# A change to a kernel

A Trainium2 kernel in raw Bass. Each change is traced through the code before it is run; then its result is given, and at the end why.

## The inputs

From the reference program:

~~~python
kernel_name = 'mk_macaron_d1_jaxref_r8_ca2da3'
_drawn_inputs = setup_inputs
def setup_inputs(seed: int=0):
    np.random.seed(seed)
    _w = jnp.asarray
    def _L0_attn_setup():
        import jax, jax.numpy as jnp
        import numpy as np
        HEADS = 16
        def _split_heads(t, h):
            b, y, hd = t.shape
            d = hd // h
            return t.reshape(b, y, h, d).transpose(0, 2, 1, 3).reshape(b * h, y, d)
        def _merge_heads(t, b, h):
            bh, y, d = t.shape
            return t.reshape(b, h, y, d).transpose(0, 2, 1, 3).reshape(b, y, h * d)
        key = jax.random.key(seed)
        ks = jax.random.split(key, 5)
        B, S, D = (8, 512, 128)
        scale = 1.0 / np.sqrt(D)
        x = jax.random.normal(ks[0], (B, S, D), dtype=jnp.float32)
        Wq = jax.random.normal(ks[1], (D, D), dtype=jnp.float32) * scale
        Wk = jax.random.normal(ks[2], (D, D), dtype=jnp.float32) * scale
        Wv = jax.random.normal(ks[3], (D, D), dtype=jnp.float32) * scale
        Wo = jax.random.normal(ks[4], (D, D), dtype=jnp.float32) * scale
        return {'x': x, 'Wq': Wq, 'Wk': Wk, 'Wv': Wv, 'Wo': Wo}
    _L0_attn_in = _L0_attn_setup()
    def _L0_ffn_setup():
        import jax, jax.numpy as jnp
        import numpy as np
        B, S, DIM = (4, 256, 128)
        E, K, HID = (8, 2, 512)
        key = jax.random.key(seed)
        ks = jax.random.split(key, 8)
        init = lambda k, sh: jax.random.normal(k, sh, jnp.float32) * 0.02
        return {'x': jax.random.normal(ks[0], (B, S, DIM), jnp.float32), 'gate_w': init(ks[1], (DIM, E)), 'gate_b': jnp.zeros((E,), jnp.float32), 'w1': init(ks[2], (E, DIM, HID)), 'b1': jnp.zeros((E, HID), jnp.float32), 'w2': init(ks[3], (E, HID, DIM)), 'b2': jnp.zeros((E, DIM), jnp.float32), 'ws1': init(ks[4], (DIM, HID)), 'bs1': jnp.zeros((HID,), jnp.float32), 'ws2': init(ks[5], (HID, DIM)), 'bs2': jnp.zeros((DIM,), jnp.float32)}
    _L0_ffn_in = _L0_ffn_setup()
    _d = {'L0_attn_x': _L0_attn_in['x'], 'L0_attn_Wq': _L0_attn_in['Wq'], 'L0_attn_Wk': _L0_attn_in['Wk'], 'L0_attn_Wv': _L0_attn_in['Wv'], 'L0_attn_Wo': _L0_attn_in['Wo'], 'L0_ffn_gate_w': _L0_ffn_in['gate_w'], 'L0_ffn_gate_b': _L0_ffn_in['gate_b'], 'L0_ffn_w1': _L0_ffn_in['w1'], 'L0_ffn_b1': _L0_ffn_in['b1'], 'L0_ffn_w2': _L0_ffn_in['w2'], 'L0_ffn_b2': _L0_ffn_in['b2'], 'L0_ffn_ws1': _L0_ffn_in['ws1'], 'L0_ffn_bs1': _L0_ffn_in['bs1'], 'L0_ffn_ws2': _L0_ffn_in['ws2'], 'L0_ffn_bs2': _L0_ffn_in['bs2']}
    _x0 = _d['L0_attn_x']
    _d['L0_attn_x'] = jax.random.normal(jax.random.fold_in(jax.random.key(seed), 1), (32, 256, 128), dtype=_x0.dtype)
    del _x0
    return _d
def setup_inputs(seed=0):
    import zlib
    import numpy as np
    out = dict(_drawn_inputs(seed))
    spreads = {'L0_ffn_gate_b': (0.0, 0.1),
     'L0_ffn_b1': (0.0, 0.416),
     'L0_ffn_b2': (0.0, 0.1),
     'L0_ffn_bs1': (0.0, 0.317),
     'L0_ffn_bs2': (0.0, 0.1)}
    factors = {}
    for name, (base, spread) in spreads.items():
        noise = np.random.default_rng([zlib.crc32(name.encode()), seed]).standard_normal(out[name].shape)
        drawn = base * np.exp(spread * noise) if base else spread * noise
        out[name] = jnp.asarray(drawn.astype(out[name].dtype))
    for name, factor in factors.items():
        out[name] = (out[name] * factor).astype(out[name].dtype)
    return out
~~~

## The kernel

This version passes the check below. Parts that the changes do not touch are left out, as marked.

~~~python
from contextlib import ExitStack
import numpy as np
import concourse.bass as bass
from concourse import mybir
F32 = mybir.dt.float32
BF16 = mybir.dt.bfloat16
I32 = mybir.dt.int32
ALU = mybir.AluOpType
ACT = mybir.ActivationFunctionType
AX = mybir.AxisListType
P = 128
HEAD = 8
EPS = 1e-5
ROOT_SEED = 0x5F3759DF
ROOT_ROUNDS = 3
BIG = 3.0e38
TILES = 8
HALF = TILES // 2
SEQS = TILES // 2
CHUNK = TILES * P
BT = 4
BLOCK = BT * P
UNIT = P
PAIR = 2 * UNIT
PAIRS = BLOCK // PAIR
UNITS = BLOCK // UNIT
RING = 4
STAGED = 4
AHEAD = 5
PER_GROUP = 4
GROUPS = ((0, 0, 2), (0, 2, 2), (1, 0, 4), (2, 0, 4), (3, 0, 2), (3, 2, 2))
ORDER = (("S", 0, 0, 8), ("R", 0), ("R", 1), ("R", 2), ("S", 1, 0, 8), ("S", 2, 0, 4), ("R", 3), ("R", 4),
         ("R", 5), ("S", 2, 4, 8), ("S", 3, 0, 8))
START = ((-12, -8, -4, 0), (8, 15, 22, 29), (50, 62, 74, 86), (98, 110, 122, 134), (163, 168, 176, 184), (191, 196, 201, 208))
FIRST_FFN = dict(stats1=-4, norm1=0, turn1=1, split=1, low=1, gate=1, route=2, gate_tanh=2, rank=3, take_ranks=3, slots=4, weights=4,
                 count=5, table=5, share=2)
SECOND_ROUTE = dict(stats1=0, norm1=1, turn1=3, split=3, gate=4, low=5, route=6, gate_tanh=6, rank=7, take_ranks=8, slots=8,
                    weights=9, count=9, table=10, share=6)
MIDDLE = dict(combine0=0, combine1=1, stats0=2, norm0=3, gram=5, ga=6, scores=7, soft1=8, head_tanh=8, turn0a=8, soft2=9, turn0b=9,
              ct=10, weff=11, out=12, att_add=13, stats1=13, norm1=14, turn1=15, split=15, gate=16, low=16, route=17, gate_tanh=18,
              rank=19, take_ranks=20, slots=20, weights=20, count=20, table=20, share=17)
LAST = dict(combine0=0, combine1=1)
PLANS = (FIRST_FFN, SECOND_ROUTE, MIDDLE, MIDDLE, LAST, LAST)
EXPERT_AT = (-12, -7, -5, -3, -1, 2, 4, 6, 8)
BIAS_AT = -10
STORE_AT = ((178, 186, 202, 204), (206, 210, 214, 220))
SENDS = (("f", 0, 0), ("f", 0, 1), ("f", 0, 2), ("f", 0, 3), ("f", 1, 0), ("f", 1, 1), ("f", 1, 2),
         ("f", 1, 3), ("g", 2, 0), ("g", 2, 1), ("g", 2, 2), ("f", 2, 0), ("g", 2, 3), ("f", 2, 1),
         ("f", 2, 2), ("g", 3, 0), ("f", 2, 3), ("g", 3, 1), ("g", 3, 2), ("f", 3, 0), ("g", 3, 3),
         ("f", 3, 1), ("f", 3, 2), ("f", 3, 3), ("g", 4, 0), ("g", 4, 1), ("g", 4, 2), ("g", 4, 3),
         ("g", 5, 0), ("g", 5, 1), ("g", 5, 2), ("g", 5, 3))
def macaron_block(nc, x, wq, wk, wv, wo, gate_w, gate_b, w1, b1, w2, b2, ws1, bs1, ws2, bs2, out):
    batch, seq, dim = x.shape
    experts, _, hidden = w1.shape
    HC = hidden // P
    NX = experts + 1
    SH = experts
    tokens = batch * seq
    chunks = tokens // CHUNK
    assert dim == P and seq == 2 * P and HC == 4 and chunks == 2 * PER_GROUP
    K2 = 2 * TILES
    HALF_SCALE = float(0.5 / np.sqrt(HEAD))
    group_tokens = [count * CHUNK for _, _, count in GROUPS]
    CAP = [t + UNIT for t in group_tokens]
    RT = [(2 * t - experts) // UNIT + experts for t in group_tokens]
    NB = [-(-r // UNITS) for r in RT]
    ODD_BLOCKS = experts // UNITS
    NP = [b * PAIRS for b in NB]
    LONE = ODD_BLOCKS * UNITS
    ALONE = [(b - ODD_BLOCKS) * PAIRS for b in NB]
    base, first_entry, rows = [], [], 0
    for j in range(len(GROUPS)):
        base.append(rows)
        first_entry.append(sum(ALONE[:j]) + j * LONE)
        rows += experts * CAP[j] + PAIR
    SHARED_ROWS = rows
    XROWS = SHARED_ROWS + 4 * PER_GROUP * CHUNK
    NU = sum(ALONE) + len(GROUPS) * LONE
    NPM = max(NP)
    RTM = NPM + LONE
    BLOCKS = []
    for what in ORDER:
        if what[0] == "S":
            BLOCKS += [("S", what[1], i) for i in range(what[2], what[3])]
        else:
            BLOCKS += [("R", what[1], i) for i in range(NB[what[1]])]
    TOTAL = len(BLOCKS)
    FIRST_STEP = min(min(START[0]) + PLANS[0]["stats1"], -2 * AHEAD) // 2
    LAST_STEP = max(TOTAL, max(STORE_AT[1]) // 2 + 1)
    with ExitStack() as ctx:
        def sb(name, shape, dt=F32):
            return ctx.enter_context(nc.sbuf_tensor(name, shape, dt))
        def sem(name):
            return ctx.enter_context(nc.semaphore(name))
        def psum(name, shape, dt=F32):
            return ctx.enter_context(nc.psum_tensor(name, shape, dt))
        xbuf = nc.dram_tensor("slots_in", [XROWS, 2 * P], BF16, kind="Internal").ap()
        ybuf = [nc.dram_tensor(f"slots_out{j}", [NB[j] * BLOCK, P], F32, kind="Internal").ap() for j in range(len(GROUPS))]
        X = sb("X", [P, chunks * TILES, P])
        w1h = sb("w1h", [P, NX, hidden], BF16)
        w1l = sb("w1l", [P, NX, hidden], BF16)
        w2h = sb("w2h", [P, NX, HC * P], BF16)
        w2l = sb("w2l", [P, NX, HC * P], BF16)
        b1row = sb("b1row", [NX * HC, P])
        b1t = sb("b1t", [P, NX * HC])
        b2x = sb("b2x", [3 * 32, P])
        b2m = sb("b2m", [3 * 32, P])
        b2p = sb("b2p", [3 * 32, 3, P], BF16)
        b2rep = sb("b2rep", [3 * 32, BT, P], BF16)
        sel = sb("sel", [3 * 32, NX, P], BF16)
        wst = sb("wst", [P, STAGED, 2, hidden])
        watt = sb("watt", [P, 4, P])
        wqT = sb("wqT", [P, P])
        wkT = sb("wkT", [P, P])
        woT = sb("woT", [P, P])
        gw = sb("gw", [P, experts])
        gb = sb("gb", [P, experts])
        idf = sb("idf", [P, P])
        onesb = sb("onesb", [P, P], BF16)
        upper = sb("upper", [P, P], BF16)
        mask = sb("mask", [P, P])
        rev = sb("rev", [P, experts])
        ecap = {cap: sb(f"ecap{cap}", [P, experts]) for cap in sorted(set(CAP))}
        tri = sb("tri", [P, experts, experts])
        nidx = sb("nidx", [1, NPM])
        lidx = sb("lidx", [1, LONE])
        second = sb("second", [1, LONE // 2, 2])
        zero = sb("zero", [P, 2, 2 * P], BF16)
        xT = sb("xT", [P, RING, 2, BLOCK], BF16)
        g32 = sb("g32", [P, 2, HC, BLOCK])
# ... lines 131 to 183 left out
        padf = sb("padf", [1, experts])
        padrow = sb("padrow", [1, len(GROUPS), experts], I32)
        cnt_i = sb("cnt_i", [P, experts], I32)
        nb_i = sb("nb_i", [P, 2, experts], I32)
# ... lines 188 to 205 left out
        c0 = psum("c0", [P, HALF, P])
# ... lines 207 to 222 left out
        xn_turned, xnT_ready = sem("xn_turned"), sem("xnT_ready")
# ... lines 224 to 228 left out
        sums_ready, count_done, count_taken = sem("sums_ready"), sem("count_done"), sem("count_taken")
# ... lines 230 to 238 left out
        def feed(L, s):
            return L * PER_GROUP + s
        def pass_no(L, s):
            return (L - 2) * PER_GROUP + s
        def chunk_of(L, s):
            return s + (L % 2) * PER_GROUP
        def group_of(L, s):
            return [j for j, (l, a, count) in enumerate(GROUPS) if l == L and a <= s < a + count][0]
        def closes_group(L, s):
            l, a, count = GROUPS[group_of(L, s)]
            return s == a + count - 1
        def norm_no(L, s, which):
            if L < 2:
                return feed(L, s)
            return 2 * PER_GROUP + 2 * pass_no(L, s) + which
        def due(h):
            found = []
            for L in range(len(PLANS)):
                for s in range(PER_GROUP):
                    names = [name for name, at in PLANS[L].items() if START[L][s] + at == h]
                    if names:
                        found.append((L, s, names))
            return found
        def routed(n):
            return BLOCKS[n][0] == "R"
        def routed_until(n):
            return sum(1 for m in range(n) if routed(m))
        def shared_until(n):
            return n - routed_until(n)
        def opens_group(n):
            return n < TOTAL and routed(n) and BLOCKS[n][2] == 0
        def entries(n):
            _, j, i = BLOCKS[n]
            pure = NB[j] - ODD_BLOCKS
            if i < pure:
                return [first_entry[j] + i * PAIRS + h for h in range(PAIRS)]
            return [first_entry[j] + ALONE[j] + (i - pure) * UNITS + h for h in range(UNITS)]
        def landed(n):
            return sum(16 * (len(entries(m)) if routed(m) else 1) for m in range(n % RING, n + 1, RING))
        def stores_until(r, slot):
            return 16 * len(range(slot, r, RING))
        def wait_apart(eng, sem, value):
            eng.wait_ge(sem, value)
            eng.sem_inc(passed, 1)
        def top_half(values):
            return values.bitcast(BF16).rearrange("p (n h) -> p n h", h=2)[:, :, 1]
        def top_halves(values):
            return values.bitcast(BF16).rearrange("p j (n h) -> p j n h", h=2)[:, :, :, 1]
        def by_tile(rows):
            return rows.rearrange("(t p) d -> p t d", p=P)
        def look_up(eng, table, n, most):
            return nc.values_load(table[0:1, bass.ds(n, 1)], engines=[eng.engine], min_val=0, max_val=most,
                                  skip_runtime_bounds_check_because="the table is built from counts that bound its values")
        def sent(eng, L, s):
            f = feed(L, s)
            eng.wait_ge(scattered[f % 2], 16 * K2 * (f // 2 + 1))
        def shared_kept(eng, L, s):
            f = feed(L, s)
            eng.wait_ge(shared_stored[f % 2], 16 * (f // 2 + 1))
        def rows_free(eng, L, s):
            f = feed(L, s)
            if f >= 2:
                sent(eng, (f - 2) // PER_GROUP, (f - 2) % PER_GROUP)
                shared_kept(eng, (f - 2) // PER_GROUP, (f - 2) % PER_GROUP)
        block = ctx.enter_context(nc.Block())
        @block.sync
        def _(sp):
            def load_x(c):
                sp.dma_start(X[:, c * TILES:(c + 1) * TILES, :].rearrange("p (b j) d -> p b j d", b=SEQS),
                             x_v[c]).then_inc(xload[min(c, PER_GROUP)], 16)
            def load_expert(n):
                e = SH if n == 0 else n - 1
                if n >= STAGED:
                    sp.wait_ge(w_lo, 2 * (n - STAGED + 1))
                sp.dma_start(wst[:, n % STAGED, 0, :], ws1 if e == SH else w1[e]).then_inc(wload[n % STAGED], 16)
                sp.dma_start(wst[:, n % STAGED, 1, :].rearrange("p (j d) -> p j d", j=HC),
                             (ws2 if e == SH else w2[e]).rearrange("(j p) d -> p j d", p=P)).then_inc(wload[n % STAGED], 16)
            def store_shared(L, s):
                f = feed(L, s)
                wait_apart(sp, split_lo, f + 1)
                row = SHARED_ROWS + f * CHUNK
                sp.dma_start(by_tile(xbuf[row:row + CHUNK, :]), xhl[:, f % 2, :, :]).then_inc(shared_stored[f % 2], 16)
            def load_block(n):
                slot = n % RING
                kind, a, i = BLOCKS[n]
                if n >= RING:
                    wait_apart(sp, up_done, HC * (n - RING + 1))
                if kind == "S":
                    assert (a, i // 2) in shared_out
                    shared_kept(sp, a, i // 2)
                    row = SHARED_ROWS + a * PER_GROUP * CHUNK + i * BLOCK
                    sp.dma_start_transpose(xT[:, slot, :, :], xbuf[row:row + BLOCK, :]).then_inc(block_in[slot], 16)
                else:
                    if i == 0:
                        pad_slots(a)
                        l, s0, count = GROUPS[a]
                        for s in range(max(s0, s0 + count - 2), s0 + count):
                            sent(sp, l, s)
                    own = entries(n)
                    span = BLOCK // len(own)
                    for h, at in enumerate(own):
                        row = look_up(sp, rtab, at, XROWS - PAIR)
                        sp.dma_start_transpose(xT[:, slot, :, h * span:(h + 1) * span], xbuf[bass.ds(row, span), :])\
                            .then_inc(block_in[slot], 16)
            def store_block(n):
                r = routed_until(n)
                _, j, i = BLOCKS[n]
                wait_apart(sp, y_ready, r + 1)
                sp.dma_start(by_tile(ybuf[j][i * BLOCK:(i + 1) * BLOCK, :]), yout[:, r % RING, :, :])\
                    .then_inc(y_stored[r % RING], 16)
            def pad_slots(j):
                sp.wait_ge(table_ready, j + 1)
                for e in range(experts):
                    row = look_up(sp, padrow[:, j, :], e, XROWS - PAIR)
                    sp.dma_start(xbuf[bass.ds(row, UNIT), :], zero[:, 0, :])\
                        .then_inc(padded, 16)
                sp.wait_ge(padded, 16 * experts * (j + 1))
            def store_chunk(L, s):
                c = chunk_of(L, s)
                wait_apart(sp, combined, pass_no(L, s) + 1)
                last_add = max(n for n in range(TOTAL) if BLOCKS[n] == ("S", L - 2, 2 * s + 1))
                sp.wait_ge(y_added, shared_until(last_add + 1))
                for b in range(SEQS):
                    src = X[:, bass.ds(c * TILES + 2 * b, 2), :]
                    dst = out[bass.ds(c * SEQS + b, 1)].rearrange("a (p j) d -> (a p) j d", j=2)
                    sp.dma_start(dst, src).then_inc(stored, 16)
            load_x(0)
            sp.dma_start(gw[:, :], gate_w).then_inc(gload, 16)
            sp.dma_start(gb[:, :], gate_b.rearrange("(a e) -> a e", a=1).to_broadcast([P, experts])).then_inc(gload, 16)
            load_x(1)
            load_expert(0)
            sp.wait_ge(b2_zeroed, 1)
            for r in range(0, 3 * 32, 32):
                sp.dma_start(b2x[r:r + experts, :], b2).then_inc(b2_loaded, 16)
                sp.dma_start(b2x[r + experts:r + NX, :], bs2.rearrange("(a d) -> a d", a=1)).then_inc(b2_loaded, 16)
            sp.dma_start(b1row[0:experts * HC, :], b1.rearrange("e (j p) -> (e j) p", p=P)).then_inc(aload, 16)
            sp.dma_start(b1row[experts * HC:NX * HC, :], bs1.rearrange("(j p) -> j p", p=P)).then_inc(aload, 16)
            for n, w in enumerate((wq, wk, wv, wo)):
                sp.dma_start(watt[:, n, :], w).then_inc(aload, 16)
            load_x(2)
            for n in range(1, STAGED):
                load_expert(n)
            shared_out = set()
            def parts(h):
                for L, s, at in due(h):
                    if "share" in at:
                        store_shared(L, s)
                        shared_out.add((L, s))
                        if (L, s) == (0, 0):
                            for c in range(3, chunks):
                                load_x(c)
                            sp.wait_ge(const_ready, 3)
                            for j in range(len(GROUPS)):
                                row = base[j] + experts * CAP[j]
                                sp.dma_start(xbuf[row:row + PAIR, :].rearrange("(p j) d -> p j d", j=2), zero[:, :, :])\
                                    .then_inc(zero_ready, 16)
                for L in (4, 5):
                    for s in range(PER_GROUP):
                        if STORE_AT[L - 4][s] == h:
                            store_chunk(L, s)
                for n in range(STAGED, NX):
                    if EXPERT_AT[n - STAGED] + 1 == h:
                        load_expert(n)
            for n in range(FIRST_STEP, LAST_STEP):
                parts(2 * n)
                if 0 <= n < TOTAL and routed(n) and opens_group(n + AHEAD):
                    store_block(n)
                if 0 <= n + AHEAD < TOTAL:
                    if opens_group(n + AHEAD) and BLOCKS[n + AHEAD][1] == 0:
                        sp.wait_ge(zero_ready, 16 * len(GROUPS))
                    load_block(n + AHEAD)
                if 0 <= n < TOTAL and routed(n) and not opens_group(n + AHEAD):
                    store_block(n)
                parts(2 * n + 1)
            sp.wait_ge(stored, 16 * SEQS * chunks)
            for t in range(RING):
                sp.wait_ge(y_stored[t], stores_until(routed_until(TOTAL), t))
                sp.wait_ge(block_in[t], landed(TOTAL - RING + (t - TOTAL) % RING))
        @block.gpsimd
        def _(pool):
            order = [0]
            def put(inst):
                order[0] += 1
                inst.then_inc(pool_order, 1)
            def settle():
                pool.wait_ge(pool_order, order[0])
            put(pool.memset(idf[:, :], 0.0))
            settle()
            pool.affine_select(out=idf[:, :], in_=idf[:, :], compare_op=ALU.not_equal, fill=1.0, base=0,
                               pattern=[[-1, P]], channel_multiplier=1).then_inc(const_ready, 1)
            put(pool.memset(upper[:, :], 0.0))
            put(pool.iota(rev[:, :], [[-1, experts]], base=experts, channel_multiplier=0, allow_small_or_imprecise_dtypes=True))
            for cap in ecap:
                put(pool.iota(ecap[cap][:, :], [[cap, experts]], base=0, channel_multiplier=0, allow_small_or_imprecise_dtypes=True))
            put(pool.memset(asum[:, :], 0.0))
            put(pool.memset(onesb[:, :], 1.0))
            settle()
            put(pool.affine_select(out=upper[:, :], in_=upper[:, :], compare_op=ALU.is_ge, fill=1.0, base=0,
                                   pattern=[[-1, P]], channel_multiplier=1))
            settle()
            pool.memset(zero[:, :, :], 0.0).then_inc(const_ready, 1)
            put(pool.memset(mask[:, :], 1.0))
            put(pool.memset(tri[:, :, :], 1.0))
            put(pool.memset(sel[:, :, :], 0.0))
            put(pool.iota(nidx[:, :], [[1, NPM]], base=0, channel_multiplier=0, allow_small_or_imprecise_dtypes=True))
            put(pool.iota(lidx[:, :], [[-1, LONE]], base=LONE - 1, channel_multiplier=0, allow_small_or_imprecise_dtypes=True))
            put(pool.iota(second[:, :, :], [[0, LONE // 2], [UNIT, 2]], base=0, channel_multiplier=0,
                          allow_small_or_imprecise_dtypes=True))
            settle()
            put(pool.affine_select(out=tri[:, :, :], in_=tri[:, :, :], compare_op=ALU.is_ge, fill=0.0, base=0,
                                   pattern=[[1, experts], [-1, experts]], channel_multiplier=0))
            mk = mask[:, :].rearrange("p (k i) -> p k i", i=HEAD)
            put(pool.affine_select(out=mk, in_=mk, compare_op=ALU.is_ge, fill=0.0, base=0,
                                   pattern=[[-HEAD, P // HEAD], [0, HEAD]], channel_multiplier=1))
            for r in range(0, 3 * 32, 32):
                settle()
                put(pool.affine_select(out=sel[:, :, :], in_=sel[:, :, :], compare_op=ALU.not_equal, fill=1.0, base=-r,
                                       pattern=[[-1, NX], [0, P]], channel_multiplier=1))
            settle()
            pool.affine_select(out=mk, in_=mk, compare_op=ALU.is_ge, fill=0.0, base=HEAD - 1,
                               pattern=[[HEAD, P // HEAD], [0, HEAD]], channel_multiplier=-1).then_inc(const_ready, 1)
            def scatter(L, s):
                f = feed(L, s)
                pool.wait_ge(split_lo, f + 1)
                wait_apart(pool, idx_ready, f + 1)
                for a in range(K2):
                    pool.indirect_dma_start(xbuf[:, :], bass.IndirectOffsetOnAxis(idx[:, f % 2, a:a + 1], 0),
                                            xhl[:, f % 2, a % TILES, :], None).then_inc(scattered[f % 2], 16)
            def gather(L, s):
                k = pass_no(L, s)
                c = chunk_of(L, s)
                j = group_of(L - 2, s)
                pool.wait_ge(table_ready, j + 1)
                if k >= 2:
                    pool.wait_ge(combined, k - 1)
                end = max(n for n in range(TOTAL) if BLOCKS[n][:2] == ("R", j)) + 1
                for t in range(RING):
                    wait_apart(pool, y_stored[t], stores_until(routed_until(end), t))
                for a in range(K2):
                    pool.indirect_dma_start(yg[:, k % 2, a, :], None, ybuf[j][:, :],
                                            bass.IndirectOffsetOnAxis(gix[:, c, a:a + 1], 0))\
                        .then_inc(gathered[k % 2][a // TILES], 16)
            for what, L, s in SENDS:
                if what == "f":
                    scatter(L, s)
                else:
                    gather(L, s)
            for i in range(2):
                pool.wait_ge(scattered[i], 16 * K2 * 2 * PER_GROUP)
        @block.tensor
        def _(pe):
            class Issued:
                turns = 0
                gates = 0
                ranks = 0
                counts = 0
            def bank_free():
                if Issued.gates:
                    pe.wait_ge(assign_ready, Issued.gates)
                if Issued.ranks:
                    pe.wait_ge(ranks_taken, Issued.ranks)
                if Issued.counts:
                    pe.wait_ge(count_taken, Issued.counts)
            def turn_attention_weights():
                pe.wait_ge(aload, 16 * 6)
                for n, m in enumerate((0, 1, 3)):
                    pe.transpose(yps[0][:, n, :], watt[:, m, :], idf[:, :])
                pe.transpose(yps[0][:, 3, 0:NX * HC], b1row[:, :], idf[0:NX * HC, 0:NX * HC]).then_inc(wT_ready, 1)
            def turn_half(n, h, bank):
                pe.wait_ge(xn_ready, n + 1)
                if h == 0:
                    bank_free()
                elif bank is c0:
                    bank_free()
                    pe.wait_ge(xnT_ready, n * 2 + 1)
                for t in range(HALF):
                    last = pe.transpose(bank[:, t, :], xn[:, n % 2, h * HALF + t, :], idf[:, :])
                last.then_inc(xn_turned, 1)
                Issued.turns += 1
            def gate(n):
                pe.wait_ge(xnT_ready, n * 2 + 2)
                for t in range(TILES):
                    last = pe.matmul(c0[:, 0, t * experts:(t + 1) * experts], xnT[:, t * P:(t + 1) * P], gw[:, :],
                                     start=True, stop=True)
                last.then_inc(gate_done, 1)
                Issued.gates += 1
            def rank(f):
                pe.wait_ge(assign_ready, f + 1)
                assert Issued.gates == f + 1
                o = c0[:, 0, 0:TILES * experts].rearrange("p (t e) -> p t e", t=TILES)
                pe.matmul(o, upper[:, :], assign[:, :, :], start=True, stop=False)
                pe.matmul(o, onesb[:, :], asum[:, :].unsqueeze(1).to_broadcast([P, TILES, experts]), start=False, stop=False)
                for t in range(1, TILES):
                    last = pe.matmul(o[:, t:, :], onesb[:, :], assign[:, 0:TILES - t, :], start=False, stop=t == TILES - 1)
                last.then_inc(rank_done, 1)
                Issued.ranks += 1
            def count(j):
                pe.wait_ge(sums_ready, j + 1)
                pe.wait_ge(xnT_ready, Issued.turns)
                pe.matmul(c0[:, 0, 0:experts], onesb[:, :], asum[:, :], start=True, stop=True).then_inc(count_done, 1)
                Issued.counts += 1
            def att_gram(n):
                pe.wait_ge(xn_ready, n + 1)
                for b in range(SEQS):
                    for j in range(2):
                        v = xn[:, n % 2, 2 * b + j, :]
                        last = pe.matmul(c1[:, b, :], v, v, start=j == 0, stop=j == 1)
                last.then_inc(gram_done, 1)
            def att_product(ready, t, lhsT, rhs, done):
                pe.wait_ge(ready, t + 1)
                for b in range(SEQS):
                    last = pe.matmul(c1[:, b, :], lhsT[:, b, :], rhs, start=True, stop=True)
                last.then_inc(done, 1)
            def att_out(n, t):
                pe.wait_ge(weff_sb, t + 1)
                pe.wait_ge(xnT_ready, n * 2 + 2)
                for h, bank in enumerate((c0, c1)):
                    for a in range(HALF):
                        tile = h * HALF + a
                        last = pe.matmul(bank[:, a, :], xnT[:, tile * P:(tile + 1) * P], weff[:, tile // 2, :],
                                         start=True, stop=True)
                    last.then_inc(att_done, 1)
            def expert_of(n):
                if not routed(n):
                    return [SH]
                return [look_up(pe, etab, at, SH) for at in entries(n)]
            def at_expert(weights, e, cols):
                return weights[:, bass.ds(e, 1), cols].rearrange("p a d -> p (a d)")
            def up(n, es):
                slot = n % RING
                span = BLOCK // len(es)
                pe.wait_ge(block_in[slot], landed(n))
                for j in range(HC):
                    bank = hps[j]
                    cols = slice(j * P, (j + 1) * P)
                    if n >= 1:
                        pe.wait_ge(gelu_done, (n - 1) * HC + j + 1)
                    for h, e in enumerate(es):
                        own = slice(h * span, (h + 1) * span)
                        pe.matmul(bank[:, own], at_expert(w1h, e, cols), xT[:, slot, 0, own], start=True, stop=False)
                        pe.matmul(bank[:, own], at_expert(w1h, e, cols), xT[:, slot, 1, own], start=False, stop=False)
                        last = pe.matmul(bank[:, own], at_expert(w1l, e, cols), xT[:, slot, 0, own], start=False, stop=True)
                    last.then_inc(up_done, 1)
            def down(n, es):
                g = n % 2
                bank = yps[g]
                tiles = BT // len(es)
                if n >= 2 and routed(n - 2):
                    pe.wait_ge(y_ready, routed_until(n - 1))
                elif n >= 2:
                    pe.wait_ge(y_added, shared_until(n - 1))
                for h, e in enumerate(es):
                    own = slice(h * tiles, (h + 1) * tiles)
                    pe.matmul(bank[:, own, :].rearrange("p t d -> p (t d)"), at_expert(sel, e, slice(0, P)),
                              b2rep[:, own, :].rearrange("p t d -> p (t d)"), start=h == 0, stop=False)
                for j in range(HC):
                    pe.wait_ge(lo_done, n * HC + (j + 1))
                    cols = slice(j * P, (j + 1) * P)
                    for t in range(BT):
                        e = es[t // tiles]
                        gh = top_half(g32[:, g, j, t * P:(t + 1) * P])
                        pe.matmul(bank[:, t, :], gh, at_expert(w2h, e, cols), start=False, stop=False)
                        pe.matmul(bank[:, t, :], gh, at_expert(w2l, e, cols), start=False, stop=False)
                        last = pe.matmul(bank[:, t, :], gl[:, g, j, t * P:(t + 1) * P], at_expert(w2h, e, cols), start=False,
                                         stop=j == HC - 1 and t == BT - 1)
                last.then_inc(down_done, 1)
            def parts(h):
                for L, s, at in due(h):
                    f, t_ = feed(L, s), pass_no(L, s)
                    n0, n1 = norm_no(L, s, 0), norm_no(L, s, 1)
                    if "gram" in at:
                        att_gram(n0)
                    if "ga" in at:
                        att_product(gram_sb, t_, gram, wkT[:, :], a_done)
                    if "scores" in at:
                        att_product(a_sb, t_, gA, wqT[:, :], scores_done)
                    if "turn0a" in at:
                        turn_half(n0, 0, c0)
                    if "turn0b" in at:
                        turn_half(n0, 1, c0)
                    if "ct" in at:
                        att_product(prob_ready, t_, prob, watt[:, 2, :], ct_done)
                    if "weff" in at:
                        att_product(ct_sb, t_, cT, woT[:, :], weff_done)
                    if "out" in at:
                        att_out(n0, t_)
                    if "turn1" in at:
                        turn_half(n1, 0, c0)
                        turn_half(n1, 1, c1)
                    if "gate" in at:
                        if f == 0:
                            pe.wait_ge(gload, 32)
                        gate(n1)
                        if f == 0:
                            turn_attention_weights()
                    if "rank" in at:
                        if f == 0:
                            pe.wait_ge(const_ready, 2)
                        rank(f)
                    if "count" in at and closes_group(L, s):
                        count(group_of(L, s))
            pe.wait_ge(const_ready, 1)
            experts_of = {}
            for n in range(FIRST_STEP, LAST_STEP):
                if 0 <= n + 2 < TOTAL:
                    if n + 2 == 0:
                        pe.wait_ge(w_lo, 2)
                        pe.wait_ge(b2_ready, 3)
                        pe.wait_ge(const_ready, 3)
                        pe.wait_ge(wT_sb, 4)
                    if opens_group(n + 2):
                        pe.wait_ge(table_ready, BLOCKS[n + 2][1] + 1)
                        pe.wait_ge(w_lo, 2 * NX)
                    experts_of[n + 2] = expert_of(n + 2)
                    up(n + 2, experts_of[n + 2])
                parts(2 * n)
                if 0 <= n + 1 < TOTAL:
                    down(n + 1, experts_of[n + 1])
                parts(2 * n + 1)
        @block.scalar
        def _(act):
            def weights_high(n):
                e = SH if n == 0 else n - 1
                act.wait_ge(wload[n % STAGED], 32 * (n // STAGED + 1))
                act.activation(w1h[:, e, :], wst[:, n % STAGED, 0, :], ACT.Copy).then_inc(w_hi, 1)
                act.activation(w2h[:, e, :], wst[:, n % STAGED, 1, :], ACT.Copy).then_inc(w_hi, 1)
            def take_attention_weights():
                act.wait_ge(wT_ready, 1)
                for n, m in enumerate((wqT, wkT, woT)):
                    act.activation(m[:, :], yps[0][:, n, :], ACT.Copy).then_inc(wT_sb, 1)
                act.activation(b1t[:, :], yps[0][:, 3, 0:NX * HC], ACT.Copy).then_inc(wT_sb, 1)
            def normalise(c, n, lows):
                g = n % 2
                act.wait_ge(rstd_ready, n + 1)
                if n >= 2:
                    act.wait_ge(xn_turned, 2 * (n - 1))
                    act.wait_ge(split_lo, lows)
                for t in range(TILES):
                    last = act.activation(xn[:, g, t, :], X[:, c * TILES + t, :], ACT.Identity, bias=nmr[:, g, t:t + 1],
                                          scale=rstd[:, g, t:t + 1])
                last.then_inc(xn_ready, 1)
            def split_high(L, s, n):
                f = feed(L, s)
                act.wait_ge(xn_ready, n + 1)
                rows_free(act, L, s)
                act.activation(xhl[:, f % 2, :, 0:P], xn[:, n % 2, :, :], ACT.Copy).then_inc(split_hi, 1)
            def take_xnT(n, h, bank):
                act.wait_ge(xn_turned, n * 2 + (h + 1))
                act.activation(xnT[:, h * HALF * P:(h + 1) * HALF * P], bank[:, :, :].rearrange("p t d -> p (t d)"), ACT.Copy)\
                    .then_inc(xnT_ready, 1)
            def take(done, t, dst, kept):
                act.wait_ge(done, t + 1)
                act.activation(dst[:, :, :], c1[:, :, :], ACT.Copy).then_inc(kept, 1)
            def gate_tanh(f):
                act.wait_ge(dlog_ready, f + 1)
                act.activation(edl[:, :], dlog[:, :], ACT.Tanh, scale=0.5).then_inc(edl_ready, 1)
            def head_tanh(t):
                act.wait_ge(hd_ready, t + 1)
                act.activation(hth[:, :, :], hd2[:, :, :], ACT.Tanh, scale=HALF_SCALE).then_inc(exp_ready, 1)
            def gelus(n):
                es = [look_up(act, etab, at, SH) for at in entries(n)] if routed(n) else [SH]
                span = BLOCK // len(es)
                for j in range(HC):
                    act.wait_ge(up_done, n * HC + (j + 1))
                    if j == 0 and n >= 2:
                        act.wait_ge(down_done, n - 1)
                    for h, e in enumerate(es):
                        own = slice(h * span, (h + 1) * span)
                        last = act.activation(g32[:, n % 2, j, own], hps[j][:, own], ACT.Gelu,
                                              bias=b1t[:, bass.ds(e * HC + j, 1)])
                    last.then_inc(gelu_done, 1)
            def take_y(n):
                r = routed_until(n)
                act.wait_ge(down_done, n + 1)
                if r >= RING:
                    act.wait_ge(y_stored[r % RING], stores_until(r, r % RING))
                act.activation(yout[:, r % RING, :, :], yps[n % 2][:, :, :], ACT.Copy).then_inc(y_ready, 1)
            def parts(h):
                for L, s, at in due(h):
                    f, t_ = feed(L, s), pass_no(L, s)
                    n0, n1 = norm_no(L, s, 0), norm_no(L, s, 1)
                    if "norm0" in at:
                        normalise(chunk_of(L, s), n0, f - 1)
                    if "norm1" in at:
                        normalise(chunk_of(L, s), n1, f if L >= 2 else f - 1)
                    if "gram" in at:
                        take(gram_done, t_, gram, gram_sb)
                    if "ga" in at:
                        take(a_done, t_, gA, a_sb)
                    if "turn0a" in at:
                        take_xnT(n0, 0, c0)
                    if "head_tanh" in at:
                        head_tanh(t_)
                    if "turn0b" in at:
                        take_xnT(n0, 1, c0)
                    if "ct" in at:
                        take(ct_done, t_, cT, ct_sb)
                    if "weff" in at:
                        take(weff_done, t_, weff, weff_sb)
                    if "split" in at:
                        split_high(L, s, n1)
                    if "turn1" in at:
                        take_xnT(n1, 0, c0)
                        take_xnT(n1, 1, c1)
                    if "gate_tanh" in at:
                        if f == 0:
                            take_attention_weights()
                        gate_tanh(f)
                for n in range(NX):
                    if EXPERT_AT[n] == h:
                        weights_high(n)
            for n in range(FIRST_STEP, LAST_STEP):
                if 0 <= n + 2 < TOTAL:
                    if opens_group(n + 2):
                        act.wait_ge(table_ready, BLOCKS[n + 2][1] + 1)
                    gelus(n + 2)
                parts(2 * n)
                if 0 <= n + 1 < TOTAL and routed(n + 1):
                    take_y(n + 1)
                parts(2 * n + 1)
        @block.vector
        def _(dve):
            class Order:
                n = 0
            def step(inst):
                Order.n += 1
                inst.then_inc(dve_order, 1)
            def settle():
                dve.wait_ge(dve_order, Order.n)
            def weights_low(n):
                e = SH if n == 0 else n - 1
                dve.wait_ge(w_hi, 2 * n + 2)
                dve.tensor_tensor(w1l[:, e, :], wst[:, n % STAGED, 0, :], w1h[:, e, :], ALU.subtract).then_inc(w_lo, 1)
                dve.tensor_tensor(w2l[:, e, :], wst[:, n % STAGED, 1, :], w2h[:, e, :], ALU.subtract).then_inc(w_lo, 1)
# ... lines 773 to 785 left out
            def tile_of(c, t):
                return X[:, bass.ds(c * TILES + t, 1), :].rearrange("p a d -> p (a d)")
# ... lines 788 to 810 left out
            def split_low(f, n):
                dve.wait_ge(split_hi, f + 1)
                dve.tensor_tensor(xhl[:, f % 2, :, P:2 * P], xn[:, n % 2, :, :], xhl[:, f % 2, :, 0:P], ALU.subtract)\
                    .then_inc(split_lo, 1)
            def over_e(ap):
                return ap.unsqueeze(2).to_broadcast([P, TILES, experts])
            def over_t(ap):
                return ap.unsqueeze(1).to_broadcast([P, TILES, experts])
            def choose(k, src):
                step(dve.reduce_max(m12[:, k, :], src, AX.X))
                settle()
                step(dve.tensor_tensor(cand[:, :, :], src, over_e(m12[:, k, :]), ALU.is_ge))
                settle()
                step(dve.tensor_tensor(cand[:, :, :], cand[:, :, :], over_t(rev[:, :]), ALU.mult))
                settle()
                step(dve.reduce_max(first[:, :], cand[:, :, :], AX.X))
                settle()
                step(dve.tensor_tensor(oh[:, k, :, :], over_t(rev[:, :]), over_e(first[:, :]), ALU.is_equal))
                settle()
            def gate_values():
                return c0[:, 0, 0:TILES * experts].rearrange("p (t e) -> p t e", t=TILES)
            def route(f):
# ... lines 833 to 843 left out
                dve.tensor_tensor(dlog[:, :], m12[:, 1, :], m12[:, 0, :], ALU.subtract).then_inc(dlog_ready, 1)
            def take_ranks(f, j):
                dve.wait_ge(rank_done, f + 1)
                dve.tensor_tensor(rk[:, :, :], gate_values(), over_t(ecap[CAP[j]][:, :]), ALU.add).then_inc(ranks_taken, 1)
                dve.wait_ge(assign_ready, f + 1)
                step(dve.reduce_sum(arow[:, :], assign[:, :, :].rearrange("p t e -> p e t"), AX.X))
                settle()
                step(dve.tensor_tensor(asum[:, :], asum[:, :], arow[:, :], ALU.add))
            def slots(L, s, j):
                f = feed(L, s)
                rows_free(dve, L, s)
# ... lines 855 to 858 left out
                settle()
                here = pos[:, bass.ds(s - GROUPS[j][1], 1), :]
                step(dve.reduce_sum(here.rearrange("p a (k t) -> p (a k) t", k=2), pick[:, :, :, :], AX.X))
                settle()
                dve.tensor_scalar(idx[:, f % 2, :], here.rearrange("p a k -> p (a k)"), float(base[j]), None, ALU.add)\
                    .then_inc(idx_ready, 1)
            def weights(c, f):
                dve.wait_ge(edl_ready, f + 1)
                step(dve.tensor_scalar(wts[:, 0, bass.ds(c * TILES, TILES)], edl[:, :], -0.25, 0.25, ALU.mult, ALU.add))
                step(dve.tensor_scalar(wts[:, 1, bass.ds(c * TILES, TILES)], edl[:, :], 0.25, 0.25, ALU.mult, ALU.add))
            def note_sums():
                settle()
                dve.tensor_copy(arow[:, 0:1], asum[:, 0:1]).then_inc(sums_ready, 1)
            def table(j):
                def bc(ap, n):
                    return ap.unsqueeze(1).to_broadcast([ap.shape[0], n, experts])
                L, s0, nch = GROUPS[j]
                np_, rt = NP[j], NP[j] + LONE
                start = ecap[CAP[j]]
# ... lines 878 to 925 left out
                def twice(values):
                    return values.unsqueeze(2).to_broadcast([1, LONE // 2, 2])
                def by_two(values):
                    return values.rearrange("a (q h) -> a q h", h=2)
                step(dve.tensor_copy(etab[:, at:at + alone], en[:, 0:alone]))
                step(dve.tensor_copy(rtab[:, at:at + alone], rowe[:, 0:alone]))
                step(dve.tensor_tensor(by_two(etab[:, mixed]), twice(en[:, alone:np_]), by_two(en[:, np_:rt]), ALU.min))
                step(dve.tensor_tensor(rowh[:, :, :], twice(rowe[:, alone:np_]), second[:, :, :], ALU.add))
                settle()
                step(dve.tensor_tensor(by_two(rtab[:, mixed]), rowh[:, :, :], by_two(rowe[:, np_:rt]), ALU.min))
                step(dve.tensor_copy(bounds[:, :, 0], start[:, :]))
                step(dve.scalar_tensor_tensor(bounds[:, :, 1], pairs, float(PAIR), start[:, :], ALU.mult, ALU.add))
# ... lines 938 to 948 left out
                def all_of(values):
                    return values.rearrange("p e k -> p (e k)").unsqueeze(1).to_broadcast([P, n, 2 * experts])
# ... lines 951 to 977 left out
            def add_shared(n):
                _, L, i = BLOCKS[n]
                dve.wait_ge(down_done, n + 1)
                settle()
                at = chunk_of(L, i // 2) * TILES + i % 2 * BT
                xa = X[:, at:at + BT, :]
                dve.scalar_tensor_tensor(xa, yps[n % 2][:, :, :], 0.5, xa, ALU.mult, ALU.add).then_inc(y_added, 1)
                Added.n += 1
            def att_soft1(t):
                dve.wait_ge(scores_done, t + 1)
                step(dve.tensor_tensor(gm[:, :, :], c1[:, :, :], mask[:, :].unsqueeze(1).to_broadcast([P, SEQS, P]), ALU.mult))
                settle()
                step(dve.reduce_sum(hd[:, :, :], gm[:, :, :].rearrange("p b (k i) -> p b i k", i=HEAD), AX.X))
                settle()
                step(dve.reduce_max(hmx[:, :], hd[:, :, :], AX.X))
                settle()
                dve.tensor_tensor(hd2[:, :, :], hd[:, :, :], hmx[:, :].unsqueeze(2).to_broadcast([P, SEQS, HEAD]), ALU.subtract)\
                    .then_inc(hd_ready, 1)
# ... lines 996 to 1014 left out
            def att_add(c, t):
                for h, bank in enumerate((c0, c1)):
                    dve.wait_ge(att_done, t * 2 + (h + 1))
                    xa = X[:, bass.ds(c * TILES + h * HALF, HALF), :]
                    dve.tensor_tensor(xa, bank[:, :, :], xa, ALU.add).then_inc(att_added, 1)
                wait_apart(dve, att_added, t * 2 + 2)
            def split_block(n):
                g = n % 2
                for j in range(HC):
                    dve.wait_ge(gelu_done, n * HC + (j + 1))
                    dve.tensor_tensor(gl[:, g, j, :], g32[:, g, j, :], top_half(g32[:, g, j, :]), ALU.subtract).then_inc(lo_done, 1)
            def parts(h):
                for L, s, at in due(h):
                    f, t_, c = feed(L, s), pass_no(L, s), chunk_of(L, s)
                    n0, n1 = norm_no(L, s, 0), norm_no(L, s, 1)
                    if "combine0" in at:
                        combine_choice(L, s, 0)
                    if "combine1" in at:
                        combine_choice(L, s, 1)
                    if "stats0" in at:
                        stats(c, n0)
                    if "soft1" in at:
                        att_soft1(t_)
                    if "soft2" in at:
                        att_soft2(t_)
                    if "att_add" in at:
                        att_add(c, t_)
                    if "stats1" in at:
                        if L == 0:
                            dve.wait_ge(xload[s], 16)
                        elif f == PER_GROUP:
                            dve.wait_ge(xload[PER_GROUP], 16 * PER_GROUP)
                        stats(c, n1)
                    if "low" in at:
                        split_low(f, n1)
                    if "route" in at:
                        route(f)
                    if "take_ranks" in at:
                        take_ranks(f, group_of(L, s))
                    if "slots" in at:
                        slots(L, s, group_of(L, s))
                    if "weights" in at:
                        weights(c, f)
                    if "count" in at and closes_group(L, s):
                        note_sums()
                    if "table" in at and closes_group(L, s):
                        table(group_of(L, s))
                for n in range(NX):
                    if EXPERT_AT[n] == h:
                        weights_low(n)
                if BIAS_AT == h:
                    split_bias()
            dve.memset(b2x[:, :], 0.0).then_inc(b2_zeroed, 1)
            for n in range(FIRST_STEP, LAST_STEP):
                if 0 <= n < TOTAL and not routed(n):
                    add_shared(n)
                parts(2 * n)
                if 0 <= n + 2 < TOTAL:
                    split_block(n + 2)
                parts(2 * n + 1)
_INS = ['L0_attn_x', 'L0_attn_Wq', 'L0_attn_Wk', 'L0_attn_Wv', 'L0_attn_Wo', 'L0_ffn_gate_w', 'L0_ffn_gate_b',
        'L0_ffn_w1', 'L0_ffn_b1', 'L0_ffn_w2', 'L0_ffn_b2', 'L0_ffn_ws1', 'L0_ffn_bs1', 'L0_ffn_ws2', 'L0_ffn_bs2']
def kernel(**inputs):
# ... lines 1078 to 1083 left out
    for name in _INS:
        a = _np.ascontiguousarray(inputs[name])
        arrays[f"in_{name}_dram"] = a
        args.append(nc.dram_tensor(f"in_{name}_dram", a.shape, _mybir.dt.from_np(a.dtype), kind="ExternalInput").ap())
    shape = arrays["in_L0_attn_x_dram"].shape
    args.append(nc.dram_tensor("out_0_dram", shape, _mybir.dt.float32, kind="ExternalOutput").ap())
# ... lines 1090 to 1093 left out
~~~

## The check

Each version is built for the chip and then run in the instruction-level simulator with its race detector on. The run must end, and the outputs must be finite and agree with the reference within bounds. A version can fail by a data race, a semaphore race, a deadlock, NaN or inf, wrong values, a read of memory that it has not written, or a refusal by the build. The simulator fills memory that was never written with NaN and refuses most reads of bytes that still belong to an earlier tile.

## Change 1, to the kernel above

~~~diff
--- before.py
+++ after.py
@@ -27,27 +27,29 @@
 RING = 4
 STAGED = 4
 AHEAD = 5
+HEAD_AHEAD = 3
+HEAD_STEPS = 7
 PER_GROUP = 4
-GROUPS = ((0, 0, 2), (0, 2, 2), (1, 0, 4), (2, 0, 4), (3, 0, 2), (3, 2, 2))
-ORDER = (("S", 0, 0, 8), ("R", 0), ("R", 1), ("R", 2), ("S", 1, 0, 8), ("S", 2, 0, 4), ("R", 3), ("R", 4),
-         ("R", 5), ("S", 2, 4, 8), ("S", 3, 0, 8))
-START = ((-12, -8, -4, 0), (8, 15, 22, 29), (50, 62, 74, 86), (98, 110, 122, 134), (163, 168, 176, 184), (191, 196, 201, 208))
+GROUPS = ((0, 0, 2), (0, 2, 2), (1, 0, 4), (2, 0, 2), (2, 2, 2), (3, 0, 2), (3, 2, 2))
+ORDER = (("S", 0, 0, 8), ("R", 0), ("R", 1), ("S", 1, 0, 2), ("R", 2), ("S", 1, 2, 8), ("R", 3), ("R", 4),
+         ("S", 2, 0, 4), ("R", 5), ("S", 2, 4, 8), ("R", 6), ("S", 3, 0, 8))
+START = ((-12, -8, 0, 4), (10, 18, 26, 34), (46, 60, 72, 84), (106, 118, 130, 142), (154, 160, 176, 184), (191, 198, 211, 218))
 FIRST_FFN = dict(stats1=-4, norm1=0, turn1=1, split=1, low=1, gate=1, route=2, gate_tanh=2, rank=3, take_ranks=3, slots=4, weights=4,
-                 count=5, table=5, share=2)
+                 count=7, table=7, share=2)
 SECOND_ROUTE = dict(stats1=0, norm1=1, turn1=3, split=3, gate=4, low=5, route=6, gate_tanh=6, rank=7, take_ranks=8, slots=8,
                     weights=9, count=9, table=10, share=6)
 MIDDLE = dict(combine0=0, combine1=1, stats0=2, norm0=3, gram=5, ga=6, scores=7, soft1=8, head_tanh=8, turn0a=8, soft2=9, turn0b=9,
               ct=10, weff=11, out=12, att_add=13, stats1=13, norm1=14, turn1=15, split=15, gate=16, low=16, route=17, gate_tanh=18,
-              rank=19, take_ranks=20, slots=20, weights=20, count=20, table=20, share=17)
+              rank=19, take_ranks=20, slots=20, weights=20, count=22, table=22, share=17)
 LAST = dict(combine0=0, combine1=1)
 PLANS = (FIRST_FFN, SECOND_ROUTE, MIDDLE, MIDDLE, LAST, LAST)
 EXPERT_AT = (-12, -7, -5, -3, -1, 2, 4, 6, 8)
 BIAS_AT = -10
-STORE_AT = ((178, 186, 202, 204), (206, 210, 214, 220))
+STORE_AT = ((172, 176, 192, 198), (214, 216, 220, 224))
 SENDS = (("f", 0, 0), ("f", 0, 1), ("f", 0, 2), ("f", 0, 3), ("f", 1, 0), ("f", 1, 1), ("f", 1, 2),
-         ("f", 1, 3), ("g", 2, 0), ("g", 2, 1), ("g", 2, 2), ("f", 2, 0), ("g", 2, 3), ("f", 2, 1),
+         ("g", 2, 0), ("f", 1, 3), ("g", 2, 1), ("g", 2, 2), ("f", 2, 0), ("g", 2, 3), ("f", 2, 1),
          ("f", 2, 2), ("g", 3, 0), ("f", 2, 3), ("g", 3, 1), ("g", 3, 2), ("f", 3, 0), ("g", 3, 3),
-         ("f", 3, 1), ("f", 3, 2), ("f", 3, 3), ("g", 4, 0), ("g", 4, 1), ("g", 4, 2), ("g", 4, 3),
+         ("f", 3, 1), ("g", 4, 0), ("g", 4, 1), ("f", 3, 2), ("f", 3, 3), ("g", 4, 2), ("g", 4, 3),
          ("g", 5, 0), ("g", 5, 1), ("g", 5, 2), ("g", 5, 3))
 def macaron_block(nc, x, wq, wk, wv, wo, gate_w, gate_b, w1, b1, w2, b2, ws1, bs1, ws2, bs2, out):
     batch, seq, dim = x.shape
@@ -399,15 +401,19 @@
                 for n in range(STAGED, NX):
                     if EXPERT_AT[n - STAGED] + 1 == h:
                         load_expert(n)
+            loaded = 0
             for n in range(FIRST_STEP, LAST_STEP):
                 parts(2 * n)
-                if 0 <= n < TOTAL and routed(n) and opens_group(n + AHEAD):
+                until = min(n + (HEAD_AHEAD if n < HEAD_STEPS else AHEAD) + 1, TOTAL)
+                early = any(opens_group(m) for m in range(loaded, until))
+                if 0 <= n < TOTAL and routed(n) and early:
                     store_block(n)
-                if 0 <= n + AHEAD < TOTAL:
-                    if opens_group(n + AHEAD) and BLOCKS[n + AHEAD][1] == 0:
+                while loaded < until:
+                    if opens_group(loaded) and BLOCKS[loaded][1] == 0:
                         sp.wait_ge(zero_ready, 16 * len(GROUPS))
-                    load_block(n + AHEAD)
-                if 0 <= n < TOTAL and routed(n) and not opens_group(n + AHEAD):
+                    load_block(loaded)
+                    loaded += 1
+                if 0 <= n < TOTAL and routed(n) and not early:
                     store_block(n)
                 parts(2 * n + 1)
             sp.wait_ge(stored, 16 * SEQS * chunks)
@@ -552,6 +558,7 @@
             def att_out(n, t):
                 pe.wait_ge(weff_sb, t + 1)
                 pe.wait_ge(xnT_ready, n * 2 + 2)
+                bank_free()
                 for h, bank in enumerate((c0, c1)):
                     for a in range(HALF):
                         tile = h * HALF + a
~~~

### Trace

**Step 1. Hunks.**
- Constants: adds `HEAD_AHEAD`, `HEAD_STEPS`. `GROUPS` splits layer 2 in two (7 groups). `ORDER`, `START`, `STORE_AT` and `SENDS` are rescheduled. `count`/`table` move to +7 (FIRST_FFN) and +22 (MIDDLE). Touches `etab`, `rtab`, `padrow`, `xbuf`, `ybuf`, bank `c0`, `asum`, `gix`.
- `sync` loop: loads go through a `loaded` counter; touches `xT`, `block_in`, `up_done`.
- `att_out`: adds `bank_free()` before writing `c0`/`c1`.

**Step 2. Sizes.** 2048 tokens give RT 31+8=39, NB 10, ALONE 16. 4096 tokens give RT 71, NB 18, ALONE 32. NPM stays 36. NU goes from 176 to 184, and `padrow` grows by 32 bytes. A group's tables are sized by `len(GROUPS)`, so group 6 has its own row. The growth is tiny.

Blocks: S0 0-7, R0 8-17, R1 18-27, S1 28-29, R2 30-47, S1 48-53, R3 54-63, R4 64-73, S2 74-77, R5 78-87, S2 88-91, R6 92-101, S3 102-109. TOTAL is 110 and LAST_STEP is max(110, 113)=113, so `parts(224)` runs in step 112 and the last store is issued.

**Step 3. Loader, first trips.** Does the assert `(a, i // 2) in shared_out` hold? Shares (0,s) come at halves -10, -6, 2, 6. At n=-3 `until` is 1 and block 0 loads. Block 4 loads at n=1 after `parts(2)`, and block 6 at n=3 after `parts(6)`. Both hold. Block 8 loads at n=5, 9 at n=6, and 10, 11, 12 at n=7. Block 12 waits `up_done` for block 8, which the tensor queue issues at step 6 and whose load went out at step 5. No cycle. From n=8 one block per step loads, as before.

Later S blocks: 28 loads at step 23 (share half 16), 48 at 43, 74 at 69 (share 63), 88 at 83 (share 89), 102 at 97 (share 123). The assert holds in each.

**Step 4. `early`.** A group-opening load may block in `pad_slots`, so the store of block n must go first. At n=13, block 18 opens and store 13 is issued before it; n=25 behaves the same for block 30. At n=49 block 54 opens, and 49 is a shared block with no store. Each store n waits on `take_y(n)`, which is at scalar step n-1.

**Step 5. Tables against group loads.** Tables fall at halves -1, 11, 44, 82, 106, 140, 164, in index order, so `table_ready, j + 1` counts properly. Opening loads are at halves 10, 26, 50, 98, 118, 146, 174, each later. `load_block` waits the last two chunks by `sent`. Each parity's next scatter depends on `slots`, whose `rows_free` waited for the previous scatter on that parity. No early completion can therefore fill the count, the hazard the Trainium skill's DMA page describes for two DMAs sharing a semaphore.

**Step 6. Pool order, for deadlock.**
- `g(2,0)` now precedes `f(1,3)`. It needs R0's stores (sync step 17), while `f(1,3)` is first needed by the sync queue at step 25. No cycle.
- `g(2,2)` needs `combined` 1 (half 47) and R1 stored at step 27. `g(3,0)` needs `combined` 3 (73) and R2 stored at step 47. Combine (3,0) is at 106.
- `f(2,3)` (slots 104) follows `g(3,0)` and is needed at 118.
- `g(4,0)` needs `combined` 7 (131) and R3 (step 63). `g(4,1)` needs `combined` 8 (143). Their combines are at 154 and 160. `f(3,3)` (slots 162) is needed at 174.
- `g(4,2)` waits 9 (155), combine at 176. `g(5,0)` waits 11 (177) and R5 (step 87), combine at 191. `g(5,2)` waits 13 (192) and R6 (sync step 101), combine at half 211, step 105. `g(5,3)` waits 14 (199), combine at 218.

Every wait looks backwards.

**Step 7. `split_high` against scatter.** (2,1) splits at 75 and needs f=7, `f(1,3)`, free after step 17 and slots 42. (3,1) at 133 needs `f(2,3)`. (3,3) at 157 needs `f(3,1)` (138). All are earlier.

**Step 8. Bank `c0` around the moved count.** For group 3, chunk (2,1) counts at half 82, between (2,2)'s `turn0b` at 81 and `out` at 84. Does count overwrite transposes not yet read? `pe.wait_ge(xnT_ready, Issued.turns)` closes that. Does `att_out` overwrite the count before it is read? The new `bank_free()` waits `count_taken` for `Issued.counts`; the vector queue reaches that table at half 82 with no need of half 84. `turn0a` of (2,2) at 80 meets ranks issued at 79: it waits `ranks_taken`, done in half 80 ahead of `soft1`. The layer 3 case is the same at 138, 140, 142. Group 0's count at -1 is guarded at `turn1` of (0,2), half 1, and group 1's at 11 by the turn at 13. Where `count_taken` is incremented is in `table`, partly left out.

**Step 9. `asum` and `assign`.** A later group must not add to `asum` before the table. Take_ranks (0,1) is at -5, table -1, the next at 3. Group 3: 80, 82, then 92. Group 5: 138, 140, then 150. `Issued.gates == f + 1` holds: gate (2,1) 76, rank 79, next gate 88; (0,2) gate 1, rank 3, next gate 5.

**Step 10. `xn`, `xnT`, `c1`.** Norm halves in layer 2 are 49, 60, 63, 74, 75, 86, 87, 98 and in layer 3 109, 120, 121, 132, 133, 144, 145, 156, in numeric order. The lows wait for n=13 is `split_lo` 10, feed 9, the earlier user of that slot. `c1` turn at 75 is consumed before gate 76, and gram is at 77.

**Step 11. `gix` and `wts`.** Table 3 at 82 rewrites chunks 0 and 1, whose gathers were combined by 61. Table 4 at 106 follows combine (2,3) at 85. Table 5 at 140 follows 119, and table 6 at 164 follows 143. Weights (2,0) at 66 follow 47.

**Step 12. Stores out.** Store (4,0) at 172 needs combine 155 and add 75. (4,2) at 192 needs 177 and add 89. (5,0) at 214 needs add 103. (5,3) at 224 needs combine 219 and add 109. `store_chunk` waits on both semaphores.

**Step 13. New neighbours on vector.** `add_shared(106)` at step 106 now falls between combine0 (211) and combine1 (212) of chunk 6, and `add_shared(89)` follows combine1 (177) of chunk 2. Are these in-place updates ordered? The Trainium skill's VectorE page says same-engine read after write is not safe without a wait. `add_shared` begins with `settle()`. `stats(c, n)` follows combine1 in MIDDLE and is given no pass number, which suggests combine's writes are settled or waited for inside. The reverse direction needs a `y_added` wait, for which `Added.n` is kept. `combine_choice` is left out, so this stays a residual risk and not a finding.

**Step 14. Bank handover and tail.** `down` picks `y_ready` or `y_added` from `routed(n - 2)`, so the new 28-29 and 74-77 interleavings are covered. For TOTAL 110 the final `landed` picks 108, 109, 106, 107, matching slots 0 to 3.

**Step 15. Weighing.** No printed line yields a cycle, an unguarded access or a bad index. The riskiest new access is `att_out` writing `c0` two halves after the count, closed by `bank_free()` waiting `count_taken`. Second is the add between two combines, resting on unseen lines. The forecast is a pass.

Verdict before the run: it passes the check (chance of passing: 84 in 100).

### Result

The version passed the check. It also gave the right result on a Trainium2 chip.

## Why change 1 passed

A near version failed with a data race:

~~~text
PsumBankConflict: PSUM bank conflict (core 0): PE WRITE(c0) and the earlier DVE READ(c0) both use PSUM bank 6, partitions 0-31, and nothing orders them: the earlier instruction is DVE instruction #1043 and engine PE is only synchronized with DVE instructions through #1042.
Prior Instruction I-34135 : DVE TensorCopy wait:S[count_done]>=4 out=[dt.float32@cnt_set:[[8, 128], [1, 8]]] in=[dt.float32@c0_set:[[512, 128], [1, 8]]]  update:S[count_taken]++1
[cut]
~~~

From that version to this one:

~~~diff
--- before.py
+++ after.py
@@ -33,6 +33,6 @@
 GROUPS = ((0, 0, 2), (0, 2, 2), (1, 0, 4), (2, 0, 2), (2, 2, 2), (3, 0, 2), (3, 2, 2))
 ORDER = (("S", 0, 0, 8), ("R", 0), ("R", 1), ("S", 1, 0, 2), ("R", 2), ("S", 1, 2, 8), ("R", 3), ("R", 4),
-         ("S", 2, 0, 4), ("R", 5), ("R", 6), ("S", 2, 4, 8), ("S", 3, 0, 8))
-START = ((-12, -8, 0, 4), (10, 18, 26, 34), (46, 60, 72, 84), (106, 118, 130, 142), (148, 153, 164, 176), (180, 187, 204, 210))
+         ("S", 2, 0, 4), ("R", 5), ("S", 2, 4, 8), ("R", 6), ("S", 3, 0, 8))
+START = ((-12, -8, 0, 4), (10, 18, 26, 34), (46, 60, 72, 84), (106, 118, 130, 142), (154, 160, 176, 184), (191, 198, 211, 218))
 FIRST_FFN = dict(stats1=-4, norm1=0, turn1=1, split=1, low=1, gate=1, route=2, gate_tanh=2, rank=3, take_ranks=3, slots=4, weights=4,
                  count=7, table=7, share=2)
@@ -46,9 +46,9 @@
 EXPERT_AT = (-12, -7, -5, -3, -1, 2, 4, 6, 8)
 BIAS_AT = -10
-STORE_AT = ((168, 172, 208, 210), (214, 216, 220, 224))
+STORE_AT = ((172, 176, 192, 198), (214, 216, 220, 224))
 SENDS = (("f", 0, 0), ("f", 0, 1), ("f", 0, 2), ("f", 0, 3), ("f", 1, 0), ("f", 1, 1), ("f", 1, 2),
          ("g", 2, 0), ("f", 1, 3), ("g", 2, 1), ("g", 2, 2), ("f", 2, 0), ("g", 2, 3), ("f", 2, 1),
          ("f", 2, 2), ("g", 3, 0), ("f", 2, 3), ("g", 3, 1), ("g", 3, 2), ("f", 3, 0), ("g", 3, 3),
-         ("f", 3, 1), ("g", 4, 0), ("g", 4, 1), ("f", 3, 2), ("g", 4, 2), ("f", 3, 3), ("g", 4, 3),
+         ("f", 3, 1), ("g", 4, 0), ("g", 4, 1), ("f", 3, 2), ("f", 3, 3), ("g", 4, 2), ("g", 4, 3),
          ("g", 5, 0), ("g", 5, 1), ("g", 5, 2), ("g", 5, 3))
 def macaron_block(nc, x, wq, wk, wv, wo, gate_w, gate_b, w1, b1, w2, b2, ws1, bs1, ws2, bs2, out):
@@ -559,4 +559,5 @@
                 pe.wait_ge(weff_sb, t + 1)
                 pe.wait_ge(xnT_ready, n * 2 + 2)
+                bank_free()
                 for h, bank in enumerate((c0, c1)):
                     for a in range(HALF):
~~~

The tightest place is bank `c0` after the delayed count. With `count=22`, chunk (2,1) issues its count at half 82. That is after `turn0b` of (2,2) at 81 and before that chunk's `out` at 84. No `turn_half` stands between them, so only the new `bank_free()` in `att_out` makes PE wait for `count_taken`.

The near version has the same `GROUPS`, the same layer 2 `START` and the same count=22, but not that line. Its message shows a DVE TensorCopy from `c0`, waiting `count_done`>=4, with PE synchronized only through #1042. The fourth count is group 3's, at half 82. The conflicting PE write is likely the first `att_out` matmul of (2,2). The waits on `weff_sb` and `xnT_ready` are met by ScalarE increments and do not cover that DVE read.

In the original kernel the count of (3,1) fell at half 130, just before `turn0a` of (3,2) in the same half. The `bank_free()` in `turn_half` protected it.

The rule is in the message and in the Trainium skill's PSUM page: two engines must not touch one bank and quadrant at once. The other differing hunks reschedule later layers and do not reach this pair.

The trace in hindsight. The forecast was right. Step 8 decided it: it asked whether `att_out` could overwrite the count, and closed that with `bank_free()` waiting `count_taken`. The near version's message confirms this is the exposed pair.



Step 8 left the increment of `count_taken` to unseen lines of `table`. The message settles it: the TensorCopy that reads `c0` carries `update:S[count_taken]++1`. Step 13 rested on the left-out `combine_choice` and guessed at its settling. The pass shows that the checker found no race between `add_shared(106)` and the combines around it, but the protecting line stays unprinted. The pass also bears out the deadlock traces of steps 3 and 6.

To carry over. When a schedule change moves a PSUM write and its reader past the guarded writes of that bank, find the next write to the bank in the new issue order and check that something orders it after the reader.
